# A change to a kernel

A Trainium2 kernel in raw Bass. Each change is traced through the code before it is run; then its result is given, and at the end why.

## The inputs

From the reference program:

~~~python
kernel_name = 'mk_seq_preln_d1_jaxref_r8_09df77'
_drawn_inputs = setup_inputs
def setup_inputs(seed: int=0):
    np.random.seed(seed)
    _w = jnp.asarray
    def _L0_attn_setup():
        import jax, jax.numpy as jnp
        import numpy as np
        HIDDEN = 512
        HEADS = 32
        D_K = HIDDEN // HEADS
        key = jax.random.key(seed)
        ks = jax.random.split(key, 5)
        scale = 1.0 / np.sqrt(HIDDEN)
        x = jax.random.normal(ks[0], (2, 256, HIDDEN), dtype=jnp.float32)
        w_q = jax.random.uniform(ks[1], (HIDDEN, HIDDEN), jnp.float32, -scale, scale)
        w_k = jax.random.uniform(ks[2], (HIDDEN, HIDDEN), jnp.float32, -scale, scale)
        w_v = jax.random.uniform(ks[3], (HIDDEN, HIDDEN), jnp.float32, -scale, scale)
        w_o = jax.random.uniform(ks[4], (HIDDEN, HIDDEN), jnp.float32, -scale, scale)
        return {'x': x, 'w_q': w_q, 'w_k': w_k, 'w_v': w_v, 'w_o': w_o}
    _L0_attn_in = _L0_attn_setup()
    def _L0_ffn_setup():
        import jax, jax.numpy as jnp
        import numpy as np
        import math
        SQRT7 = math.sqrt(7.0)
        EPS = 1e-05
        def int4_quant(x):
            beta = jnp.mean(jnp.abs(x), axis=-1, keepdims=True)
            x_q = jnp.clip(jnp.round(x * SQRT7 / (beta + EPS)), -8, 7)
            return x_q * (beta * SQRT7) / SQRT7
        def int8_quant(x):
            gamma = jnp.max(jnp.abs(x), axis=-1, keepdims=True)
            x_q = jnp.clip(jnp.round(x * 127.0 / (gamma + EPS)), -128, 127)
            return x_q * gamma / 127.0
        def bitlinear(x, w, scale):
            w_mean = jnp.mean(jnp.abs(w))
            w_q = jnp.clip(jnp.round(w / (w_mean + EPS)), -1.0, 1.0)
            w_eff = w_q * w_mean * scale
            return jnp.einsum('...i,oi->...o', x, w_eff)
        key = jax.random.key(seed)
        ks = jax.random.split(key, 4)
        H, I = (512, 1376)
        B, S = (2, 256)
        x = jax.random.normal(ks[0], (B, S, H), dtype=jnp.float32)
        w_gate = jax.random.uniform(ks[1], (I, H), jnp.float32, -1.0, 1.0) / np.sqrt(H)
        w_up = jax.random.uniform(ks[2], (I, H), jnp.float32, -1.0, 1.0) / np.sqrt(H)
        w_down = jax.random.uniform(ks[3], (H, I), jnp.float32, -1.0, 1.0) / np.sqrt(I)
        ones = jnp.ones((1,), jnp.float32)
        return {'x': x, 'w_gate': w_gate, 'w_up': w_up, 'w_down': w_down, 's_gate': ones, 's_up': ones, 's_down': ones}
    _L0_ffn_in = _L0_ffn_setup()
    _d = {'L0_attn_x': _L0_attn_in['x'], 'L0_attn_w_q': _L0_attn_in['w_q'], 'L0_attn_w_k': _L0_attn_in['w_k'], 'L0_attn_w_v': _L0_attn_in['w_v'], 'L0_attn_w_o': _L0_attn_in['w_o'], 'L0_ffn_w_gate': _L0_ffn_in['w_gate'], 'L0_ffn_w_up': _L0_ffn_in['w_up'], 'L0_ffn_w_down': _L0_ffn_in['w_down'], 'L0_ffn_s_gate': _L0_ffn_in['s_gate'], 'L0_ffn_s_up': _L0_ffn_in['s_up'], 'L0_ffn_s_down': _L0_ffn_in['s_down']}
    _x0 = _d['L0_attn_x']
    _d['L0_attn_x'] = jax.random.normal(jax.random.fold_in(jax.random.key(seed), 1), (2, 1024, 512), dtype=_x0.dtype)
    del _x0
    return _d
def setup_inputs(seed=0):
    import zlib
    import numpy as np
    out = dict(_drawn_inputs(seed))
    spreads = {}
    factors = {}
    for name, (base, spread) in spreads.items():
        noise = np.random.default_rng([zlib.crc32(name.encode()), seed]).standard_normal(out[name].shape)
        drawn = base * np.exp(spread * noise) if base else spread * noise
        out[name] = jnp.asarray(drawn.astype(out[name].dtype))
    for name, factor in factors.items():
        out[name] = (out[name] * factor).astype(out[name].dtype)
    return out
~~~

## The kernel

This version passes the check below. Parts that the changes do not touch are left out, as marked.

~~~python
from contextlib import ExitStack
import numpy as np
import concourse.bass as bass
from concourse import mybir
ALU = mybir.AluOpType
ACT = mybir.ActivationFunctionType
AX = mybir.AxisListType
F32 = mybir.dt.float32
BF16 = mybir.dt.bfloat16
FP16 = mybir.dt.float16
I32 = mybir.dt.int32
I16 = mybir.dt.int16
P = 128
BATCH, SEQ, HID = 2, 1024, 512
HEADS, DK = 32, 16
INTER = 1376
# ... lines 17 to 25 left out
KT = HID // P
# ... lines 27 to 29 left out
GH = 4
HALF = 512
# ... lines 32 to 36 left out
PAIRS = SH // 2
# ... lines 38 to 42 left out
IT = (INTER + P - 1) // P
ILAST = INTER - (IT - 1) * P
MEAN_BANK = 7
# ... lines 46 to 55 stand in the diff
SUP_ITEMS = 4 * UNIT_ITEMS
JOBS_AHEAD = 6
S_BANKS, T_BANK, T_BANKS, AV_BANK, JOB_BANK = 3, 3, 3, 6, 7
# ... lines 59 to 62 left out
CHUNKS = ((0, 512), (512, 512), (1024, INTER - 1024))
NCH = len(CHUNKS)
WCOL = KT * INTER
DCOL = IT * HID
XRING = 8
TAIL = 16
def build(nc, x, wqT, wkT, wvT, woT, wgT, wuT, wdT, s_gate, s_up, s_down, out):
    ctx = ExitStack()
    with ctx:
        def sb(name, shape, dt):
            return ctx.enter_context(nc.sbuf_tensor(name, shape, dt))
        def sem(name):
            return ctx.enter_context(nc.semaphore(name))
# ... lines 76 to 79 left out
        QK = sb("QK", [P, 2, PAIRS, 2, SEQ], FP16)
        PB = sb("PB", [P, 3, GH, HALF], F32)
# ... lines 82 to 85 left out
        wo = sb("wo", [P, KT, HID], F32)
# ... lines 87 to 93 left out
        ones = sb("ones", [P, P], F32)
# ... lines 95 to 106 left out
        rnorm = sb("rnorm", [P, 3], F32)
        qkscale = sb("qkscale", [P, 3], F32)
# ... lines 109 to 115 stand in the diff
        wfac = sb("wfac", [P, 3], F32)
        gu = sb("gu", [P, 3], F32)
# ... lines 118 to 122 left out
        magic_neg = sb("magic_neg", [P, 1], F32)
# ... lines 124 to 130 left out
        def xin(t):
            if t < 4:
                return PB[:, 0, t]
            if t < BT:
                return XV[:, 3, (t - 4) * HID:(t - 3) * HID]
            return XV[:, 2, (t - BT) * HID:(t - BT + 1) * HID]
        xnr = PB[:, 1]
        tern = [tg[:, :, :].rearrange("p k n -> p (k n)"), tu[:, :, :].rearrange("p k n -> p (k n)"),
                td[:, :, :].rearrange("p k n -> p (k n)")]
        QUARTERS = (INTER, INTER, DCOL // 4)
# ... lines 141 to 150 stand in the diff
        den = qk32[:, :, 0:256]
        xh = XV[:, 0, 0:1024].rearrange("p (s n) -> p s n", s=2)
        att = XV[:, 0, 1024:2048].rearrange("p (s g t) -> p s g t", s=2, g=SPB)
        junk = XV[:, 0, 2048:2560]
        hin = XV[:, 3, 0:2 * INTER].rearrange("p (s n) -> p s n", s=2)
        rel = XV[:, 3, 2 * INTER:2 * INTER + 1024].rearrange("p (s n) -> p s n", s=2)
        xr = wqk[:, :, :, :, :].rearrange("p a b k n -> p (a b k n)").bitcast(F32).rearrange("p (t n) -> p t n", t=XRING)
        outt = PB[:, 1, 0:2]
# ... lines 159 to 162 left out
        qiT = PB[:, 2].rearrange("p h n -> p (h n)").bitcast(BF16)[:, 0:2 * IT * P].rearrange(
            "p (s k t) -> p s k t", s=2, k=IT)
        wraw = [t[:, :, :].rearrange("p k n -> p (k n)").bitcast(F32)[:, 0:KT * HID].rearrange("p (k n) -> p k n", k=KT)
                for t in (td, tu)] + [wo[:, :, :]]
        wv = PB[:, 2].rearrange("p h n -> p (h n)").bitcast(FP16).rearrange("p (a k n) -> p a k n", a=2, k=KT)
# ... lines 168 to 170 left out
        ps = ctx.enter_context(nc.psum_tensor("ps", [P, 8, 512], F32))
        x_in = [sem(f"x_in{r}") for r in range(TILES)]
        s_in, wo_in = sem("s_in"), sem("wo_in")
        raw_in = [[sem(f"raw_in{w}_{h}") for h in range(2)] for w in range(3)]
        consts, ident_ok, id_zero = sem("consts"), sem("ident_ok"), sem("id_zero")
        bn_step, stats, var_ok, rs_ready = sem("bn_step"), sem("stats"), sem("var_ok"), sem("rs_ready")
        xn_ready, xt_psum, xt_copy = sem("xn_ready"), sem("xt_psum"), sem("xt_copy")
        v_psum, v_copy = sem("v_psum"), sem("v_copy")
        w_abs, w_tot, w_psum, w_fac, w_step = sem("w_abs"), sem("w_tot"), sem("w_psum"), sem("w_fac"), sem("w_step")
        w_round, w_tern = ([sem(f"{name}{w}") for w in range(3)] for name in ("w_round", "w_tern"))
        s_psum3 = sem("s_psum3")
        job_psum, job_copy, job_split, spl_step = sem("job_psum"), sem("job_copy"), sem("job_split"), sem("spl_step")
# ... lines 183 to 187 left out
        w_high, w_low, xl_ready, v_back = sem("w_high"), sem("w_low"), sem("xl_ready"), sem("v_back")
        vg_ready, vg_ones = sem("vg_ready"), sem("vg_ones")
# ... lines 190 to 205 left out
        hmx_ready, hw_ready, agu_ready, gu_step, magic_set = (sem("hmx_ready"), sem("hw_ready"), sem("agu_ready"),
                                                              sem("gu_step"), sem("magic_set"))
        qt_psum, qt_copy, d_psum, o_ready = sem("qt_psum"), sem("qt_copy"), sem("d_psum"), sem("o_ready")
        out_done = [sem(f"out_done{r}") for r in range(4)]
        scal_ok, down_zero, waits_carried = sem("scal_ok"), sem("down_zero"), sem("waits_carried")
        block = ctx.enter_context(nc.Block())
        def own_wait(eng, semaphore, value):
            eng.wait_ge(semaphore, value)
            eng.sem_inc(waits_carried, 1)
# ... lines 215 to 238 left out
        def job_in(unit):
            n = unit + JOBS_AHEAD
            return n if 0 <= unit and n < JOBS else None
        def tile_bank(t):
            return t % 4 if t < BT else 6 + t % 2
        def pe_tile_transpose(pe, t):
            pe.wait_ge(xn_ready, t + 1)
            back = 4 if t < BT else 2
            if t == BT:
                pe.wait_ge(job_copy, JOBS_AHEAD)
# ... lines 249 to 251 left out
            for k in range(KT):
                last = nc.tensor.transpose(ps[:, tile_bank(t), k * P:(k + 1) * P], xnr[:, t % 4, k * P:(k + 1) * P], ident[:])
            last.then_inc(xt_psum, 1)
        PRODUCTS = ((0, 0), (0, 1), (1, 0))
        def pe_tile_values(pe, t, k):
            if k == 0:
                if t == 0:
                    pe.wait_ge(w_low, 3)
# ... lines 260 to 265 left out
            for m, (a, b) in enumerate(PRODUCTS):
                last = nc.tensor.matmul(ps[:, 4 + t % 2, :], xparts[t // BT][:, a, k, t % BT * P:(t % BT + 1) * P],
# ... lines 268 to 277 stand in the diff
            nc.tensor.matmul(ps[:, NORM_BANK[w], w:w + 1], ones[:], sqsum[:, w:w + 1], start=True, stop=True)\
                .then_inc(wn_psum, 1)
        def pe_job(pe, n, m):
            sup, qk, half = job_of(n)
            k, (a, b) = m // 3, PRODUCTS[m % 3]
            if m == 0:
                if n >= JOBS_AHEAD:
                    pe.wait_ge(job_copy, n)
                    pe.wait_ge(w_low, 5)
                    if n == JOBS_AHEAD:
                        pe.wait_ge(rows_used, 1)
                    if n - JOBS_AHEAD in WEIGHT_MEANS:
                        pe.wait_ge(w_step, 3 * WEIGHT_MEANS.index(n - JOBS_AHEAD) + 1)
                else:
                    pe.wait_ge(w_low, 2 - qk)
                    pe.wait_ge(xt_copy, 4 + 4 * half)
                    pe.wait_ge(xl_ready, 4 + 4 * half)
                    if n >= 2:
                        pe.wait_ge(job_copy, n - 1)
# ... lines 297 to 302 left out
        def pe_scores(pe, sup, unit, k):
            qt, p, side, kh = item_of(k)
            set_, half = unit // 2, unit % 2
            at = item_at(sup, unit, k)
            if k == 0:
                if unit == 0:
                    pe.wait_ge(k_stack, sup * 64 + 64)
                if unit < 2:
                    pe.wait_ge(q_stack[half], sup * 64 + 64)
# ... lines 312 to 331 left out
        def pe_max_rows(pe, unit):
# ... lines 333 to 338 left out
            dst = ps[0:2 * GH, rows_bank(unit), :].bitcast(FP16)
# ... lines 340 to 343 left out
        def pe_scoresT(pe, sup, step, i):
            unit, kt = step // KEYT, step % KEYT
            set_, half = unit // 2, unit % 2
            side, p = i % 2, i // 2
            place = tile_place(sup * 4 + unit, kt, i)
            if kt == 0 and i == 0:
                pe.wait_ge(nm_in[half], sup * 64 + 32 * (set_ + 2))
# ... lines 351 to 356 stand in the diff
                             QK[rows, sup % 2, 2 * set_ + p, 1, kt * P:(kt + 1) * P],
                             QK[rows, sup % 2, 2 * set_ + p, 0, half * HALF:(half + 1) * HALF],
                             start=True, stop=True).then_inc(st_psum, 1)
        def pe_av(pe, sup, step):
# ... lines 361 to 363 left out
            if kt == 0:
                if unit % 2 == 0:
                    pe.wait_ge(vg_ready, sup * 2 + (set_ + 1))
                if at > 0:
                    pe.wait_ge(os_copy, at)
            for h in range(GH):
                last = nc.tensor.matmul(ps[32 * h:32 * h + 32, AV_BANK, :], Vg[:, set_, kt, h, :],
                                        PB[:, (sup * STEPS + step) % 3, h, :], start=(kt == 0), stop=(kt == KEYT - 1))
# ... lines 372 to 546 left out
        def _(pe):
# ... lines 548 to 557 left out
            for n in range(JOBS_AHEAD):
# ... lines 559 to 564 left out
                if n == 3:
                    pe.wait_ge(s_in, 48)
                    nc.tensor.matmul(ps[:, 4, 0:3], ones[0:1, :], srow[:], start=True, stop=True).then_inc(s_psum3, 1)
# ... lines 568 to 573 left out
            for t in range(TILES):
# ... lines 575 to 577 left out
                for k in range(KT):
                    pe_tile_values(pe, t, k)
                    if k % 2 == 1:
# ... lines 581 to 586 stand in the diff
            pe.wait_ge(s_used, SUP_ITEMS * SUPERS)
# ... lines 588 to 594 stand in the diff
                if tile_at(p):
                    pe_gate_up(pe, p, 0)
# ... lines 597 to 607 left out
        def act_tile_copy(act, t):
            b = t // BT
            act.wait_ge(xt_psum, t + 1)
            nc.scalar.activation(xparts[b][:, 0, :, t % BT * P:(t % BT + 1) * P],
                                 ps[:, tile_bank(t), :].rearrange("p (k t) -> p k t", k=KT), ACT.Copy, scale=X_SCALE)\
                .then_inc(xt_copy, 1)
        def act_value_copy(act, t):
# ... lines 615 to 617 left out
            nc.scalar.activation(XV[:, 3 - t // BT, t % BT * HID:(t % BT + 1) * HID], ps[:, 4 + t % 2, :], ACT.Copy,
                                 scale=vback[:, 1:2])\
                .then_inc(v_copy, 1)
        def act_job(act, n):
            act.wait_ge(job_psum, n + 1)
            if n >= 2:
                act.wait_ge(job_split, n - 1)
            nc.scalar.activation(qk32[:, n % 2, :], ps[:, job_bank(n), :], ACT.Copy,
                                 scale=1.0 / (X_SCALE * W_SCALE)).then_inc(job_copy, 1)
        def act_squares(act, w):
            act.wait_ge(wn_in[w], 16)
            nc.scalar.activation(wpart[w][:, 0].bitcast(BF16), wraw[w], ACT.Square, accum_out=sqsum[:, w:w + 1])\
                .then_inc(wn_sum, 1)
        def act_weights(act, w, c, n):
            act.wait_ge(wn_scale, CHAIN.index(w) + 1)
# ... lines 633 to 650 stand in the diff
            at = sup * STEPS + step
            act.wait_ge(st_psum, n + 1)
            if i == 0 and at >= 3:
                act.wait_ge(av_done, at - 2)
            nc.scalar.activation(PB[:, at % 3, i, :], ps[:, tile_bank_of(tile_place(sup * 4 + step // KEYT, step % KEYT, i)), :],
                                 ACT.Exp, scale=exp_reg).then_inc(probs, 1)
        def act_sums(act, at):
            act.wait_ge(av_done, KEYT * (at + 1))
            act.wait_ge(os_out[at % 2], 16 * (at // 2 + 1))
            nc.scalar.activation(OS[:, at % 2, :], ps[:, AV_BANK, :], ACT.Copy).then_inc(os_copy, 1)
        def act_rows(act, at):
            act.wait_ge(rows_psum, at + 1)
            act.wait_ge(nm_in[at % 2], 32 * (at // 2 + 1))
            nc.scalar.activation(nmT[:, at % 2, :], ps[0:2 * GH, rows_bank(at), :].bitcast(FP16)[:, 0:HALF],
                                 ACT.Copy).then_inc(rows_used, 1)
        def act_superunit(act, sup, last):
            for step in range(STEPS):
                at, r = sup * 4 + step // KEYT, step % KEYT
# ... lines 669 to 674 stand in the diff
                    act_sums(act, at - 1)
# ... lines 676 to 687 stand in the diff
                act_sums(act, UNITS - 1)
        def act_abs_x(act, t):
# ... lines 690 to 694 left out
            nc.scalar.activation(junk, xh[:, t % 2, :], ACT.Abs, scale=1.0 / HID,
                                 accum_out=bsum[:, t % 4:t % 4 + 1]).then_inc(x_abs, 1)
        def act_xq_copy(act, t):
# ... lines 698 to 700 left out
            nc.scalar.activation(xqT[:, t % 2].rearrange("p k t -> p (k t)"), ps[:, 1, :].bitcast(I16)[:, 0:HID],
                                 ACT.Copy, bias=-INT_BIAS).then_inc(xq_copy, 1)
# ... lines 703 to 715 left out
        def act_inner_copy(act, t):
# ... lines 717 to 722 left out
            nc.scalar.activation(qiT[0:ILAST, t % 2, 10, :], src[0:ILAST, 6 * P:7 * P],
                                 ACT.Copy, bias=-INT_BIAS).then_inc(qt_copy, 1)
            act.wait_ge(qt_psum, t * 2 + 2)
            nc.scalar.activation(qiT[:, t % 2, 0:8, :].rearrange("p k t -> p (k t)"), ps[:, 6, :].bitcast(I16),
                                 ACT.Copy, bias=-INT_BIAS).then_inc(qt_copy, 1)
        @block.scalar
        def _(act):
# ... lines 730 to 744 left out
            act_weights(act, 2, 0, HID)
# ... lines 746 to 751 left out
            for t in range(TILES):
                if t in EARLY_TRANSPOSES:
# ... lines 754 to 767 stand in the diff
                act_gate(act, p, 1)
                if tile_at(p - 1):
# ... lines 770 to 782 left out
        def dve_stats(dve, j):
            dve.wait_ge(bn_step, j * 4 + 4)
            if j > 0:
                dve.wait_ge(xn_ready, j * 4)
# ... lines 787 to 789 left out
        def dve_normalise(dve, t):
# ... lines 791 to 795 left out
            nc.vector.tensor_scalar(xnr[:, t % 4, :], xin(t), bag[:, t % 4, 0:1], rstd[:, t % 4:t % 4 + 1],
                                    ALU.subtract, ALU.mult).then_inc(xn_ready, 1)
        def dve_tiles(dve, j):
            for r in range(4):
                dve_bn(dve, j * 4 + r)
            dve_stats(dve, j)
# ... lines 802 to 812 stand in the diff
            nc.vector.tensor_tensor(wfac[:, w:w + 1], scal[:, w:w + 1], wmean[:, w:w + 1], ALU.mult)\
                .then_inc(w_step, 1)
            dve.wait_ge(w_step, 3 * w + 3)
            nc.vector.reciprocal(wrec[:, w:w + 1], wrec[:, w:w + 1]).then_inc(w_fac, 1)
        def dve_total_squares(dve, w):
            c = CHAIN.index(w)
            dve.wait_ge(wn_psum, c + 1)
            nc.vector.tensor_scalar(sqtot[:, w:w + 1], ps[:, NORM_BANK[w], w:w + 1], 1e-30, None, ALU.max).then_inc(wn_tot, 1)
        def dve_scales(dve, w):
# ... lines 822 to 824 left out
            nc.vector.tensor_scalar(own, rnorm[:, w:w + 1], HALF_RANGE / float(np.sqrt(HID)), None, ALU.mult)\
# ... lines 826 to 829 left out
            nc.vector.tensor_scalar(wscale[:, w:w + 1], own, W_SCALE, None, ALU.mult).then_inc(wn_scale, 1)
        def dve_exp_scale(dve):
            nc.vector.tensor_tensor(expscale[:, 0:1], qkscale[:, 0:1], qkscale[:, 1:2], ALU.mult).then_inc(wn_step, 1)
# ... lines 833 to 837 left out
        def dve_v_back(dve):
            dve.wait_ge(wn_scale, 3)
            nc.vector.tensor_scalar(vback[:, 0:1], wscale[:, 2:3], X_SCALE, None, ALU.mult).then_inc(wn_step, 1)
            dve.wait_ge(wn_step, 9)
            nc.vector.reciprocal(vback[:, 1:2], vback[:, 0:1]).then_inc(v_back, 1)
        def dve_weights(dve, w, c, n, order):
            dve.wait_ge(w_high, order)
            nc.vector.scalar_tensor_tensor(out=wpart[w][:, 1, :, c:c + n], in0=wraw[w][:, :, c:c + n], scalar=wscale[:, w:w + 1],
                                           in1=wpart[w][:, 0, :, c:c + n], op0=ALU.mult, op1=ALU.subtract).then_inc(w_low, 1)
        def dve_tile_rest(dve, t):
            dve.wait_ge(xt_copy, t + 1)
            high = xparts[t // BT][:, 0, :, t % BT * P:(t % BT + 1) * P]
            nc.vector.scalar_tensor_tensor(out=xparts[t // BT][:, 1, :, t % BT * P:(t % BT + 1) * P],
                                           in0=ps[:, tile_bank(t), :].rearrange("p (k t) -> p k t", k=KT), scalar=X_SCALE,
                                           in1=high, op0=ALU.mult, op1=ALU.subtract).then_inc(xl_ready, 1)
        def dve_max(dve, sup, unit, k):
# ... lines 854 to 860 left out
            nc.vector.tensor_reduce(mx[:, v % 2, idx, kh:kh + 1], ps[:, at % S_BANKS, :], AX.X, ALU.max).then_inc(s_used, 1)
            if k == UNIT_ITEMS - 1:
# ... lines 863 to 865 left out
                nc.vector.tensor_reduce(nm[:, v % 2, :], mx[:, v % 2, :, :], AX.X, ALU.max, negate=True).then_inc(nm_ready, 1)
        def dve_superunit(dve, sup, last):
            for step in range(STEPS):
                at, r = sup * 4 + step // KEYT, step % KEYT
                if at in WEIGHT_MEANS:
                    if r == 0:
                        dve_total(dve, WEIGHT_MEANS.index(at))
                    if r == 1:
                        dve_factor(dve, WEIGHT_MEANS.index(at))
# ... lines 875 to 881 left out
        def dve_tail(dve):
            nc.vector.tensor_scalar(wfd[:], wfac[:, 2:3], 1.0 / 127.0, None, ALU.mult).then_inc(scal_ok, 1)
            dve.wait_ge(scal_ok, 2)
            nc.vector.tensor_copy(gu[:, 0:2], wfac[:, 0:2]).then_inc(gu_step, 1)
            nc.vector.tensor_scalar(gu[:, 2:3], wfac[:, 1:2], -1.0, None, ALU.mult).then_inc(gu_step, 1)
            dve.wait_ge(gu_step, 2)
            nc.vector.tensor_tensor(gu[:, 2:3], gu[:, 2:3], wfac[:, 1:2], ALU.max).then_inc(gu_step, 1)
            dve.wait_ge(gu_step, 3)
            for t in range(BT):
# ... lines 891 to 897 stand in the diff
                    dve_quant(dve, t - 4)
        def dve_reciprocal(dve, b):
            dve.wait_ge(den_in[b], 16)
            nc.vector.reciprocal(den[:, b, :], den[:, b, :]).then_inc(den_rec, 1)
        def dve_x2(dve, t):
# ... lines 903 to 905 left out
            nc.vector.tensor_tensor(xs, ps[:, out_bank(t), :], xs, ALU.add).then_inc(x2_ready, 1)
# ... lines 907 to 915 left out
        def dve_quant(dve, t):
# ... lines 917 to 920 left out
            nc.vector.tensor_scalar(bq[:, s, 0:1], mean, frstd[:, t:t + 1], Q_EPS, ALU.mult, ALU.add).then_inc(q_step, 1)
# ... lines 922 to 924 left out
            nc.vector.tensor_scalar(agu[:, s, :], gu[:], mean, frstd[:, t:t + 1], ALU.mult, ALU.mult).then_inc(agu_ready, 1)
# ... lines 926 to 931 left out
            nc.vector.tensor_scalar(xh[:, s, :], xh[:, s, :], bq[:, s, 2:3], MAGIC16, ALU.mult, ALU.add).then_inc(q_step, 1)
# ... lines 933 to 935 left out
        def dve_inner(dve, t, c):
# ... lines 937 to 942 left out
            nc.vector.tensor_tensor(chunk, ps[:, 4 + n % 2, 0:width], rel[:, n % 2, 0:width], ALU.mult).then_inc(h_ready, 1)
# ... lines 944 to 946 left out
        def dve_inner_scale(dve, t):
# ... lines 948 to 953 left out
            nc.vector.tensor_reduce(top, hmx[:, s, 0:NCH], AX.X, ALU.max).then_inc(hm_step, 1)
            dve.wait_ge(hm_step, n + 1)
            nc.vector.tensor_scalar(h[:, 0:1], top, agu[:, s, 2:3], Q_EPS, ALU.mult, ALU.add).then_inc(hm_step, 1)
            nc.vector.tensor_scalar(h[:, 3:4], top, agu[:, s, 2:3], wfd[:, 0:1], ALU.mult, ALU.mult).then_inc(hw_ready, 1)
# ... lines 958 to 960 left out
            nc.vector.tensor_scalar(h[:, 2:3], h[:, 1:2], agu[:, s, 1:2], 127.0, ALU.mult, ALU.mult).then_inc(hs_ready, 1)
        def dve_out(dve, t):
# ... lines 963 to 966 left out
            nc.vector.scalar_tensor_tensor(out=outt[:, t % 2, :], in0=ps[:, 7, :], scalar=hm[:, t % 2, 3:4],
                                           in1=xr[:, t % XRING, :], op0=ALU.mult, op1=ALU.add).then_inc(o_ready, 1)
# ... lines 969 to 971 left out
        def _(dve):
# ... lines 973 to 1009 left out
            nc.vector.tensor_copy(scal[:], ps[:, 4, 0:3]).then_inc(scal_ok, 1)
# ... lines 1011 to 1014 left out
            for k in range(4 * AHEAD):
# ... lines 1016 to 1021 left out
                if k in (15, 19, 23, 27):
                    t = 8 + (k - 15) // 2
                    dve_tile_rest(dve, t)
                    dve_tile_rest(dve, t + 1)
                    if t < 12:
                        dve_normalise(dve, t + 4)
# ... lines 1028 to 1033 stand in the diff
                if tile_at(p - 2):
                    dve_out(dve, p - 2)
                if p >= 1 and tile_at(p + 1):
# ... lines 1037 to 1047 left out
        def cast(out_, in_):
            return nc.gpsimd.tensor_scalar(out_, in_, 1.0, 0.0, ALU.mult, ALU.add)
        def pool_split_job(pool, n):
            s = n % 2
            own_wait(pool, job_copy, n + 1)
            if n >= 2:
                own_wait(pool, parts_out[s], 32 * (n // 2))
            cast(spl[:, s, 0, :], qk32[:, s, :]).then_inc(spl_step, 1)
            own_wait(pool, spl_step, n + 1)
            nc.gpsimd.tensor_tensor(spl[:, s, 1, :], qk32[:, s, :], spl[:, s, 0, :], ALU.subtract).then_inc(job_split, 1)
        def pool_split_max(pool, sup, unit):
            s = unit % 2
            n = sup * 12 + unit * 3
            own_wait(pool, nm_ready, sup * 4 + (unit + 1))
            if sup * 4 + unit >= 1:
                own_wait(pool, rows_psum, sup * 4 + unit)
# ... lines 1064 to 1067 left out
            nc.gpsimd.tensor_scalar(high, v, 1.0 / AUX_HIGH, 0.0, ALU.mult, ALU.add).then_inc(nm_step, 1)
            own_wait(pool, nm_step, n + 1)
            nc.gpsimd.tensor_scalar(w, high, AUX_HIGH, 0.0, ALU.mult, ALU.add).then_inc(nm_step, 1)
            own_wait(pool, nm_step, n + 2)
            nc.gpsimd.tensor_tensor(w, v, w, ALU.subtract).then_inc(nm_step, 1)
            own_wait(pool, nm_step, n + 3)
            nc.gpsimd.tensor_scalar(low, w, 1.0 / AUX_LOW, 0.0, ALU.mult, ALU.add).then_inc(nm_parts, 1)
        def pool_values(pool, sup, set_, batch, group):
# ... lines 1076 to 1079 left out
                src = flat[:, bass.ds((1 - batch) * 4096, 4096)].rearrange("p (k n) -> p k n", k=KEYT)
            src = src[:, :, bass.ds(group * P + set_ * 64, 64)].rearrange("p k (h d) -> p k h d", h=GH)
            nc.gpsimd.tensor_copy(Vg[:, set_, :, :, 0:DK], src).then_inc(vg_ready, 1)
# ... lines 1083 to 1089 stand in the diff
                at = sup * 4 + step // KEYT
                if at + 1 < UNITS:
                    pool_split_max(pool, (at + 1) // 4, (at + 1) % 4)
                if job_in(at - 1):
                    pool_split_job(pool, job_in(at - 1))
                if step == 0:
                    own_wait(pool, av_done, sup * STEPS)
                    pool_values(pool, sup, 1, batch, group)
                if step == 2 * KEYT and not last:
                    own_wait(pool, av_done, sup * STEPS + 16)
                    pool_values(pool, sup + 1, 0, nbatch, ngroup)
# ... lines 1101 to 1113 stand in the diff
            b, at = t // BT, t % BT * P
            if t == 0:
# ... lines 1116 to 1122 stand in the diff
            if t >= 2:
                own_wait(pool, o_psum, t - 1)
            nc.gpsimd.tensor_tensor(att[:, t % 2, :, :], num[b][:, :, at:at + P], rdn[:, b, :, at:at + P], ALU.mult)\
                .then_inc(att_ready, 1)
        def pool_rstd(pool, t):
            r = t % 4
            own_wait(pool, f_stats, t + 1)
            nc.gpsimd.tensor_scalar(vpe[:, r:r + 1], fbag[:, t, 1:2], LN_EPS, 1.0, ALU.add, ALU.mult).then_inc(f_var, 1)
            own_wait(pool, f_var, t + 1)
            nc.gpsimd.tensor_tensor(frstd[:, t:t + 1], vpe[:, r:r + 1], expo[:, r:r + 1], ALU.pow).then_inc(f_rs, 1)
        @block.gpsimd
        def _(pool):
# ... lines 1135 to 1140 left out
            g.memset(ones[:], 1.0).then_inc(consts, 1)
            g.memset(magic[:], MAGIC).then_inc(consts, 1)
            g.memset(magic16[:], MAGIC16).then_inc(magic_set, 1)
            g.memset(magic_neg[:], -MAGIC).then_inc(magic_set, 1)
            pool.wait_ge(consts, 1)
            def rstds(j):
                own_wait(pool, stats, j + 1)
                if not first(j, 1):
                    own_wait(pool, xn_ready, j * 4)
                g.tensor_scalar(vpe[:], bag[:, :, 1], LN_EPS, 1.0, ALU.add, ALU.mult).then_inc(var_ok, 1)
                own_wait(pool, var_ok, j + 1)
# ... lines 1152 to 1163 left out
            def norm_root(w):
                own_wait(pool, wn_tot, CHAIN.index(w) + 1)
# ... lines 1166 to 1176 left out
            own_wait(pool, vg_ones, 1)
            own_wait(pool, v_copy, BT)
# ... lines 1179 to 1184 stand in the diff
            for t in range(TILES):
                pool_rstd(pool, t)
                if t + 2 < TILES:
                    pool_att(pool, t + 2)
        def sp_parts_out(sp, n):
            sup, qk, half = job_of(n)
            sp.wait_ge(job_split, n + 1)
            for part in range(2):
                dst = parts_d[sup, qk, :, part, :, half * HALF:(half + 1) * HALF]
                sp.dma_start(dst, spl[:, n % 2, part, :]).then_inc(parts_out[n % 2], 16)
        def sp_stack(sp, sup, qk, start, n, landed):
            heads = parts_d[sup, qk].rearrange("(p s) a d t -> s (a d) p t", s=2)
            for side in range(2):
                at = side * SIDE
                high, both = heads[side, 0:DK, :, start:start + n], heads[side, :, :, start:start + n]
                for first_row, src in ((0, high), (DK, both)) if qk == 0 else ((0, both), (2 * DK, high)):
                    rows = src.shape[0]
                    sp.dma_start(QK[at + first_row:at + first_row + rows, sup % 2, :, qk, start:start + n], src)\
# ... lines 1203 to 1209 left out
        def sp_stack_q(sp, sup, half):
            sp.wait_ge(parts_out[half], sup * 64 + 64)
# ... lines 1212 to 1219 left out
        def sp_max_rows(sp, at):
            sup, unit = at // 4, at % 4
            set_, half = unit // 2, unit % 2
            sp.wait_ge(rows_used, at + 1)
            for side in range(2):
                row = side * SIDE + ROWS
                sp.dma_start(QK[row:row + 2, sup % 2, 2 * set_:2 * set_ + 2, 0, half * HALF:(half + 1) * HALF],
                             nmT[side * GH:(side + 1) * GH, at % 2, :]).then_inc(nm_in[half], 16)
        def sp_sums_out(sp, at):
            unit, batch, group = at % 4, at // 4 // SPB, at // 4 % SPB
            gl, half = unit // 2, unit % 2
# ... lines 1231 to 1233 left out
        def sp_superunit(sp, sup, last):
            for unit in range(4):
                at = sup * 4 + unit
                n = job_in(at - 1)
# ... lines 1238 to 1241 left out
                if at + 1 < UNITS:
                    sp_max_rows(sp, at + 1)
# ... lines 1244 to 1251 left out
                        sp_rdn_in(sp, 0)
                if at == UNITS - 5:
# ... lines 1254 to 1260 stand in the diff
                sp_sums_out(sp, UNITS - 1)
        def sp_den_in(sp, b):
# ... lines 1263 to 1274 left out
        def sp_tail_loads(sp):
            sp.wait_ge(job_split, 4 * SUPERS)
# ... lines 1277 to 1280 left out
            for g in range(SPB):
                sp.dma_start(wo[:, g, :], woT[g * P:(g + 1) * P, :].rearrange("(h d) n -> d h n", d=DK)).then_inc(wo_in, 16)
        def sp_residual_loads(sp):
            for t in range(XRING):
# ... lines 1285 to 1300 stand in the diff
            landed = raw_in[2][h]
            k0, off = c0 // HID, c0 % HID
            dst, src_k, c = XV[:, s, 0:half], k0, 0
            if off:
                sp.dma_start(dst[:, 0:HID - off], w[:, k0, off:HID]).then_inc(landed, 16)
                c, src_k = HID - off, k0 + 1
            n = min((half - c) // HID, IT - 1 - src_k)
            sp.dma_start(dst[:, c:c + n * HID].rearrange("p (k n) -> p k n", n=HID), w[:, src_k:src_k + n, :])\
                .then_inc(landed, 16)
            c, src_k = c + n * HID, src_k + n
            if src_k < IT - 1:
                sp.dma_start(dst[:, c:half], w[:, src_k, 0:half - c]).then_inc(landed, 16)
            else:
                sp.dma_start(dst[0:ILAST, c:half], wdT[(IT - 1) * P:, :]).then_inc(landed, 16)
        @block.sync
        def _(sp):
# ... lines 1317 to 1339 left out
            for n in (2, 3):
                sp_parts_out(sp, n)
# ... lines 1342 to 1349 stand in the diff
                sp.wait_ge(os_out[r], 32 * SUPERS + 16)
            sp_den_in(sp, 1)
# ... lines 1352 to 1362 left out
_WEIGHTS = {"wqT": "L0_attn_w_q", "wkT": "L0_attn_w_k", "wvT": "L0_attn_w_v", "woT": "L0_attn_w_o",
            "wgT": "L0_ffn_w_gate", "wuT": "L0_ffn_w_up", "wdT": "L0_ffn_w_down"}
# ... lines 1365 to 1381 left out
~~~

## The check

Each version is built for the chip and then run in the instruction-level simulator with its race detector on. The run must end, and the outputs must be finite and agree with the reference within bounds. A version can fail by a data race, a semaphore race, a deadlock, NaN or inf, wrong values, a read of memory that it has not written, or a refusal by the build. The simulator fills memory that was never written with NaN and refuses most reads of bytes that still belong to an earlier tile.

## Change 1, to the kernel above

~~~diff
--- before.py
+++ after.py
@@ -46,10 +46,12 @@
 LATE = 1
 ROWS_AT = 1
 UNIT_TILES = 4 * KEYT + 1
-WEIGHT_LOADS = (13, 18, 23)
-WEIGHT_SUMS = (14, 19, 24)
-WEIGHT_MEANS = (16, 21, 26)
-WEIGHT_ROUNDS = (17, 22, 27)
+PIECES = 16
+WEIGHT_LOADS = (None, 13, 20)
+WEIGHT_SUMS = (None, 14, 21)
+WEIGHT_MEANS = (None, 17, 24)
+WEIGHT_ROUNDS = (None, 17, 24)
+WEIGHT_SIGNS = (None, 18, 25)
 JOBS = 4 * SUPERS
 UNITS = 4 * SUPERS
 UNIT_ITEMS = 32
@@ -109,7 +111,7 @@
         wscale = sb("wscale", [P, 3], F32)
         vback = sb("vback", [P, 2], F32)
         expscale = sb("expscale", [P, 3], F32)
-        wsum = sb("wsum", [P, 3, 4], F32)
+        wsum = sb("wsum", [P, 3, PIECES], F32)
         wtot = sb("wtot", [P, 3], F32)
         wmean = sb("wmean", [P, 3], F32)
         wrec = sb("wrec", [P, 3], F32)
@@ -141,10 +143,17 @@
         DQ = DCOL // 4
         def raw(w, q):
             n = QUARTERS[w]
+            if w == 0 and q < 2:
+                return QK[:, 1].rearrange("p q h t -> p (q h t)").bitcast(F32)[:, q * n:(q + 1) * n]
+            if w == 0:
+                return (wo[:, :, :], PB[:, 0])[q - 2].rearrange("p k n -> p (k n)")[:, 0:n]
             return XV[:, (0, 3)[q // 2], q % 2 * n:(q % 2 + 1) * n]
         def ternq(w, q):
             n = (WCOL, WCOL, DCOL)[w] // 4
             return tern[w][:, q * n:(q + 1) * n]
+        def piece(view, w, m):
+            n = QUARTERS[w] // 4
+            return view(w, m // 4)[:, m % 4 * n:(m % 4 + 1) * n]
         num = [XV[:, 1, :].rearrange("p (g t) -> p g t", g=SPB), XV[:, 2, :].rearrange("p (g t) -> p g t", g=SPB)]
         rdn = QK[:, :, :, :, :].rearrange("p s q h t -> p (s q h t)").bitcast(F32).rearrange(
             "p (b g t) -> p b g t", b=BATCH, g=SPB)
@@ -268,10 +277,13 @@
                                         wv[:, b, k, :], start=(k == 0 and m == 0), stop=(k == KT - 1 and m == 2))
             if k == KT - 1:
                 last.then_inc(v_psum, 1)
+        def mean_bank(w):
+            return MEAN_BANK if w else 3
         def pe_mean(pe, w):
             pe.wait_ge(w_tot, w + 1)
-            pe.wait_ge(job_copy, WEIGHT_MEANS[w] + JOBS_AHEAD)
-            nc.tensor.matmul(ps[:, MEAN_BANK, 8 * w:8 * w + 1], ones[:], wtot[:, w:w + 1], start=True, stop=True)\
+            if w > 0:
+                pe.wait_ge(job_copy, min(JOBS, WEIGHT_MEANS[w] + JOBS_AHEAD))
+            nc.tensor.matmul(ps[:, mean_bank(w), 8 * w:8 * w + 1], ones[:], wtot[:, w:w + 1], start=True, stop=True)\
                 .then_inc(w_psum, 1)
         def pe_norm(pe, w):
             pe.wait_ge(wn_sum, CHAIN.index(w) + 1)
@@ -351,6 +363,7 @@
                 if sup == 0 and unit == 0:
                     pe.wait_ge(aux_in, 128)
                     pe.wait_ge(v_copy, TILES)
+                    pe.wait_ge(w_fac, 1)
             pe_tile_free(pe, place)
             rows = slice(side * SIDE, side * SIDE + AUG)
             nc.tensor.matmul(ps[:, tile_bank_of(place), :],
@@ -581,6 +594,8 @@
                         item = items(2)
                         if item == 44:
                             pe_max_rows(pe, 0)
+                if t == 9:
+                    pe_mean(pe, 0)
             for sup in range(SUPERS):
                 pe_superunit(pe, sup, sup == SUPERS - 1)
             pe.wait_ge(os_copy, UNITS)
@@ -588,7 +603,7 @@
             pe.wait_ge(rows_used, UNITS)
             pe.wait_ge(x2_ready, BT)
             for w in range(3):
-                pe.wait_ge(w_tern[w], 4)
+                pe.wait_ge(w_tern[w], PIECES if w else 4)
             pe.wait_ge(w_fac, 3)
             pe_xq_transpose(pe, 0)
             for p in range(TILES + 1):
@@ -633,18 +648,37 @@
             act.wait_ge(wn_sum, CHAIN.index(w) + 1)
             nc.scalar.activation(wpart[w][:, 0, :, c:c + n], wraw[w][:, :, c:c + n], ACT.Copy, scale=wscale[:, w:w + 1])\
                 .then_inc(w_high, 1)
-        def act_abs(act, w, q):
-            act.wait_ge(raw_in[w][q // 2], 48 if (w, q // 2) == (2, 1) else 32)
-            if w > 0 and q == 0:
-                act.wait_ge(w_low, 5)
-            if w == 2 and q == 3:
+        def act_abs(act, w, m):
+            half = m // (PIECES // 2)
+            if m % (PIECES // 2) == 0:
+                act.wait_ge(raw_in[w][half], 48 if (w, half) == (2, 1) else 32)
+                if m == 0:
+                    act.wait_ge(w_low, 5)
+            if w == 2 and m == 12:
                 act.wait_ge(down_zero, 1)
-            nc.scalar.activation(ternq(w, q), raw(w, q), ACT.Abs, accum_out=wsum[:, w, q:q + 1]).then_inc(w_abs, 1)
-        def act_ternary(act, w, q):
-            if w == 0 and q == 0:
-                act.wait_ge(magic_set, 2)
-            act.wait_ge(w_round[w], q + 1)
-            nc.scalar.activation(ternq(w, q), raw(w, q), ACT.Sign, bias=magic_neg[:]).then_inc(w_tern[w], 1)
+            nc.scalar.activation(piece(ternq, w, m), piece(raw, w, m), ACT.Abs, accum_out=wsum[:, w, m:m + 1]).then_inc(w_abs, 1)
+        def act_abs_gate(act, q):
+            if q % 2 == 0:
+                act.wait_ge(raw_in[0][q // 2], 32)
+                act.wait_ge(w_low, 3)
+            nc.scalar.activation(ternq(0, q), raw(0, q), ACT.Abs, accum_out=wsum[:, 0, q:q + 1]).then_inc(w_abs, 1)
+        def act_ternary_gate(act, q):
+            act.wait_ge(magic_set, 2)
+            act.wait_ge(w_round[0], q + 1)
+            nc.scalar.activation(ternq(0, q), raw(0, q), ACT.Sign, bias=magic_neg[:]).then_inc(w_tern[0], 1)
+        def act_ternary(act, w, m):
+            act.wait_ge(w_round[w], m // 4 + 1)
+            nc.scalar.activation(piece(ternq, w, m), piece(raw, w, m), ACT.Sign, bias=magic_neg[:]).then_inc(w_tern[w], 1)
+        def act_pieces(act, at, r):
+            if r < 2:
+                return
+            for w in (1, 2):
+                m = 6 * (at - WEIGHT_SUMS[w]) + r - 2
+                if 0 <= m < PIECES:
+                    act_abs(act, w, m)
+                m = 6 * (at - WEIGHT_SIGNS[w]) + r - 2
+                if 0 <= m < PIECES:
+                    act_ternary(act, w, m)
         exp_reg = nc.scalar.alloc_register("exp_reg")
         def act_exp(act, sup, step, i):
             n = sup * 4 * STEPS + 4 * step + i
@@ -669,6 +703,7 @@
                 if r == 0 and job_in(at - 1):
                     act_job(act, job_in(at - 1))
                 act_exp(act, sup, step, 0)
+                act_pieces(act, at, r)
                 act_exp(act, sup, step, 1)
                 act_exp(act, sup, step, 2)
                 if r == 0 and at > 0:
@@ -676,12 +711,6 @@
                 act_exp(act, sup, step, 3)
                 if r == 1 and at + 1 < UNITS:
                     act_rows(act, at + 1)
-                if r in (4, 6):
-                    for w in range(3):
-                        if at - WEIGHT_SUMS[w] in (0, 1):
-                            act_abs(act, w, 2 * (at - WEIGHT_SUMS[w]) + r // 6)
-                        if at - WEIGHT_ROUNDS[w] in (0, 1):
-                            act_ternary(act, w, 2 * (at - WEIGHT_ROUNDS[w]) + r // 6)
                 if last and step in (22, 24):
                     act_abs_x(act, (step - 22) // 2)
             if last:
@@ -754,14 +783,19 @@
                     for n in range(2):
                         act_tile_copy(act, EARLY_TRANSPOSES[t] + n)
                 act_value_copy(act, t)
+                if t in (0, 1, 2, 3):
+                    act_abs_gate(act, t)
+                if t in (11, 12, 13, 14):
+                    act_ternary_gate(act, t - 11)
                 if t == 11:
                     act_rows(act, 0)
             act.wait_ge(es_ready, 1)
+            act.wait_ge(w_tern[0], 4)
             act.reg_load(exp_reg, expscale[0:1, 2:3].bitcast(I32))
             for sup in range(SUPERS):
                 act_superunit(act, sup, sup == SUPERS - 1)
             for w in range(3):
-                act.wait_ge(w_tern[w], 4)
+                act.wait_ge(w_tern[w], PIECES if w else 4)
             act_xq_copy(act, 0)
             for p in range(TILES):
                 act_gate(act, p, 0)
@@ -802,11 +836,11 @@
             for r in range(4):
                 dve_normalise(dve, j * 4 + r)
         def dve_total(dve, w):
-            dve.wait_ge(w_abs, 4 * w + 4)
-            nc.vector.reduce_sum(wtot[:, w:w + 1], wsum[:, w, :], AX.X).then_inc(w_tot, 1)
+            dve.wait_ge(w_abs, 4 + PIECES * w)
+            nc.vector.reduce_sum(wtot[:, w:w + 1], wsum[:, w, 0:PIECES if w else 4], AX.X).then_inc(w_tot, 1)
         def dve_factor(dve, w):
             dve.wait_ge(w_psum, w + 1)
-            nc.vector.tensor_scalar(wmean[:, w:w + 1], ps[:, MEAN_BANK, 8 * w:8 * w + 1], 1.0 / (INTER * HID), None, ALU.mult)\
+            nc.vector.tensor_scalar(wmean[:, w:w + 1], ps[:, mean_bank(w), 8 * w:8 * w + 1], 1.0 / (INTER * HID), None, ALU.mult)\
                 .then_inc(w_step, 1)
             dve.wait_ge(w_step, 3 * w + 1)
             nc.vector.tensor_scalar(wrec[:, w:w + 1], wmean[:, w:w + 1], Q_EPS, None, ALU.add).then_inc(w_step, 1)
@@ -891,7 +925,7 @@
                 dve_x2(dve, t)
                 if t == 1:
                     for w in range(3):
-                        dve.wait_ge(w_tern[w], 4)
+                        dve.wait_ge(w_tern[w], PIECES if w else 4)
                     dve_centre(dve, 0)
                     dve_centre(dve, 1)
                 if t in (4, 5):
@@ -1028,6 +1062,9 @@
                         dve_normalise(dve, t + 5)
                 if k == 33:
                     dve_weights(dve, 0, 256, 256, 5)
+                    dve_total(dve, 0)
+                if k == 41:
+                    dve_factor(dve, 0)
             for sup in range(SUPERS):
                 dve_superunit(dve, sup, sup == SUPERS - 1)
             for p in range(TILES + 2):
@@ -1083,7 +1120,7 @@
         def pool_round(pool, w, q):
             if q == 0:
                 own_wait(pool, w_fac, w + 1)
-            own_wait(pool, w_abs, 4 * w + 4)
+            own_wait(pool, w_abs, 4 + PIECES * w)
             nc.gpsimd.tensor_scalar(raw(w, q), raw(w, q), wrec[:, w:w + 1], MAGIC, ALU.mult, ALU.add).then_inc(w_round[w], 1)
         def pool_superunit(pool, sup, batch, group, nbatch, ngroup, last):
             for step in range(0, STEPS, KEYT):
@@ -1101,13 +1138,13 @@
                 if at == UNITS - 3:
                     pool_att(pool, 0)
                     pool_att(pool, 1)
-                for w in range(3):
+                for w in (1, 2):
                     if at - WEIGHT_ROUNDS[w] in (0, 1):
                         for q in range(2 * (at - WEIGHT_ROUNDS[w]), 2 * (at - WEIGHT_ROUNDS[w]) + 2):
                             pool_round(pool, w, q)
-                if at == WEIGHT_ROUNDS[1] + 2:
-                    own_wait(pool, w_tern[1], 4)
-                    own_wait(pool, vg_ready, 2 * (at // 4) + 2)
+                if at == WEIGHT_SIGNS[1] + 3:
+                    own_wait(pool, w_tern[1], PIECES)
+                    own_wait(pool, job_split, job_in(at - 1) + 1)
                     nc.gpsimd.memset(XV[ILAST:P, 3, 2 * DQ - HID:2 * DQ], 0.0).then_inc(down_zero, 1)
                     pool.wait_ge(down_zero, 1)
         def pool_att(pool, t):
@@ -1116,7 +1153,7 @@
                 pool.wait_ge(num_in[0], 16)
                 pool.wait_ge(rdn_in[0], 64)
                 for w in range(3):
-                    pool.wait_ge(w_tern[w], 4)
+                    pool.wait_ge(w_tern[w], PIECES if w else 4)
             if t == BT:
                 pool.wait_ge(num_in[1], 16)
                 pool.wait_ge(rdn_in[1], 64)
@@ -1179,6 +1216,8 @@
             pool_values(pool, 0, 0, 0, 0)
             own_wait(pool, vg_ready, 1)
             pool_split_max(pool, 0, 0)
+            for q in range(4):
+                pool_round(pool, 0, q)
             own_wait(pool, v_copy, TILES)
             for sup in range(SUPERS):
                 pool_superunit(pool, sup, sup // SPB, sup % SPB, (sup + 1) // SPB, (sup + 1) % SPB, sup == SUPERS - 1)
@@ -1254,7 +1293,7 @@
                     sp_tail_loads(sp)
                 if at == UNITS - 3:
                     sp_residual_loads(sp)
-                for w in range(3):
+                for w in (1, 2):
                     if at - WEIGHT_LOADS[w] in (0, 1):
                         sp_weight_half(sp, w, at - WEIGHT_LOADS[w])
             if last:
@@ -1285,16 +1324,21 @@
                 sp.dma_start(xr[:, t, :], x[t * P:(t + 1) * P, :]).then_inc(xr_in[t], 16)
         def sp_weight_half(sp, w, h):
             if w == 0:
+                if h == 1:
+                    sp.wait_ge(w_low, 3)
+                    sp.wait_ge(xn_ready, 4)
+                for q in (2 * h, 2 * h + 1):
+                    sp.dma_start(raw(0, q), wgT[q * P:(q + 1) * P, :]).then_inc(raw_in[0][h], 16)
+                return
+            if w == 1:
                 if h == 0:
                     sp.wait_ge(job_psum, 4 * SPB)
                 else:
                     sp.wait_ge(vg_ready, 2 * SPB)
-            else:
-                sp.wait_ge(w_tern[w - 1], 2 * h + 2)
-            if w < 2:
                 for q in (2 * h, 2 * h + 1):
-                    sp.dma_start(raw(w, q), (wgT, wuT)[w][q * P:(q + 1) * P, :]).then_inc(raw_in[w][h], 16)
+                    sp.dma_start(raw(1, q), wuT[q * P:(q + 1) * P, :]).then_inc(raw_in[1][h], 16)
                 return
+            sp.wait_ge(w_tern[1], PIECES // 2 * (h + 1))
             w = wdT[0:(IT - 1) * P, :].rearrange("(k p) n -> p k n", p=P)
             half = 2 * DQ
             s, c0 = ((0, 0), (3, half))[h]
@@ -1342,8 +1386,11 @@
                 sp_stack_q(sp, 0, n - 2)
             sp_parts_out(sp, 4)
             sp_parts_out(sp, 5)
+            sp_weight_half(sp, 0, 0)
+            sp_weight_half(sp, 0, 1)
+            sp_max_rows(sp, 0)
+            sp.wait_ge(w_tern[0], 4)
             sp_aux_rows(sp, 1)
-            sp_max_rows(sp, 0)
             for sup in range(SUPERS):
                 sp_superunit(sp, sup, sup == SUPERS - 1)
             for r in range(2):
~~~

### Trace

1. Hunks in order:
- The schedule tuples become `(None, ...)` for gate, up moves to units 13–20, down to units 20–27. `PIECES = 16` and `WEIGHT_SIGNS` are new.
- `wsum` grows to `[P, 3, 16]`.
- `raw(0, q)` now lies in `QK[:, 1]`, `wo` and `PB[:, 0]`. `piece` is new.
- `mean_bank(0)` is PSUM bank 3, and `pe_mean(pe, 0)` moves after values of t = 9.
- The first `pe_scoresT` adds a wait on `w_fac`.
- ACT works up and down in sixteenths through `act_pieces`, and gate in quarters inside the value loop.
- DVE does total 0 at k = 33 and factor 0 at k = 41.
- Pool rounds gate after `pool_split_max(0, 0)`. `down_zero` moves to unit 21.
- SP loads gate early and puts `sp_aux_rows(sp, 1)` behind `w_tern[0] >= 4`.
- End waits become 4, 16, 16.

2. Counts of `w_abs`. Gate gives 4, up brings 20, down 36. `dve_total` and `pool_round` wait for `4 + PIECES * w` = 4, 20, 36. ACT alone increments, in that order, so the counts agree. `reduce_sum` reads 4 columns for gate and 16 for the others. `accum_out=wsum[:, w, m:m + 1]` writes each of them.

3. Trips of `act_pieces` for w = 1. Unit 14 with r 2..7 gives m 0..5, unit 15 gives 6..11, and unit 16 gives 12..15 at r 2..5. The total comes at unit 17. Signs: unit 18 m 0..5 waits for `w_round[1]` up to 2 (Pool, unit 17). Unit 19 m 6..11 waits for up to 3 and unit 20 m 12..15 for 4 (Pool, unit 18). For w = 2: sums at 21–23, mean at 24, rounds at 24–25, signs at 25–27. Each producer stands at an earlier unit, or in the same unit on another engine that does not wait for that step. `pool_att(pool, 0)` at unit 29 finds 16.

4. Piece geometry. QUARTERS 1376 gives n = 344, and DCOL // 4 = 1408 gives n = 352. Four pieces tile a quarter exactly. Both views use the same offset, since WCOL // 4 = 1376.

5. Could down land on up data still in use? Half 0 in XV slot 0 waits for `w_tern[1] >= 8`, which covers pieces 0..7, quarters 0 and 1. Half 1 in slot 3 waits for 16. The sign is the last reader of each and follows Pool's round. SP at unit 21 waits for ACT unit 20, r = 5. By then SP has already issued `sp_max_rows` for unit 22, so ACT's unit 20 needs nothing behind that wait.

6. The zeroing. The memset covers partitions 96..127, columns 2304..2816 of slot 3. SP writes only `dst[0:ILAST, ...]` there, so the two are disjoint. Down piece 14 (2112..2464) is the first to touch those columns, and ACT waits for `down_zero` at m = 12. Pool waits for `w_tern[1]` 16 and for `job_split` 27, which `job_in(20)` = 26 of the same unit has already issued. No cycle.

7. Means 1 and 2 in bank 7. `pe_mean(1)` waits for `job_copy` 23, so job 22 has been copied. Job 23 waits for `w_step` 3 * 1 + 1 = 4, the read of the mean. For w = 2 the values are 30 and 7, with job 30. `index` still gives 1 and 2 because of the leading None. The call in `pe_superunit` is left out. The printed DVE code uses `at in WEIGHT_MEANS`, which tolerates None.

8. New homes of gate. `QK[:, 1]` holds 4096 fp32 per partition by the shape of `QK` (PAIRS = 4), and 2752 are used. `wo` and `PB[:, 0]` hold 2048 each against 1376. Who owns these bytes earlier? `wo` is `wraw[2]`, the value weights, and SP waits for `w_low` 3. PE waits for the same count before the first value product, so v is among the first three. DVE's read follows ACT's by `w_high`. `PB[:, 0]` holds x tiles 0..3, and `xn_ready` 4 closes their last read. `QK[:, 1]` gets its first printed use from `sp_aux_rows(sp, 1)`, now later. Memsets in left-out lines cannot be checked.

9. Who reuses them? ACT's first exp writes `PB[:, 0]` after ACT's own `w_tern[0]` 4 wait. SP writes sup 1 rows of `QK` and later `wo` after its own wait for 4. Pool's in-place rounds come before the signs through `w_round[0]`. All three are ordered. `tg`, written early now, is not among the `wraw` views, which use td, tu and wo. Its allocation is left out.

10. Bank 3 at t = 9. Scores use banks 0..2, values 4 and 5, and transposes from t = 8 on banks 6 and 7. The last transpose in bank 3 was t = 7. Job 1 (half 1) waits for `xt_copy` 8 and `xl_ready` 8 on PE, so both readers of that transpose are finished. Afterwards `T_BANK = 3` is reused by the first scoresT, which waits for `w_fac` 1, behind the mean read. `rows_bank(0)` is left out. Job 6, whose bank is 7, waits for `rows_used` 1, which points to bank 7.

11. Deadlock in the prologue? ACT at t = 0 waits for the gate DMA, which SP issues after parts 4 and 5, whose jobs precede the t loop on PE. At the end of t = 9 PE waits for `w_tot` 1, which DVE gives after k = 33. With `items(2)` twice per tile, PE has issued 40 items by then, so 34 exist. `dve_weights(..., 5)` at k = 33 needs ACT's fifth `w_high`, in lines left out. Item 37 would already stall PE inside t = 9 on that DVE step, so the passing order must place it earlier.

12. Next, DVE factor at k = 41 needs item 41, issued at t = 10, k = 1. Values 10 need only ACT copies before it. ACT at t = 11 waits for `w_round[0]` 1. Pool needs `nm_ready` 1 (k = 31), `w_fac` 1 and `w_abs` 4, none behind ACT's t = 11. `act_rows(0)` follows, then SP's `rows_used` 1, then `w_tern[0]` 4 at t = 14. PE's `aux_in` 128 in unit 0 comes after. The chain closes without a cycle. Item 44's row transpose needs Pool's split, which stands before the rounds.

13. Operands. Pool touches SBUF only. The gate mean is one fp32 column with `start=True`. `raw_in[0][h]` gets two DMAs, 32. `magic_set` 2 is waited for before the gate signs. `wsum` grows by 144 bytes.

14. Weighing. No count, byte range or order disagrees. The riskiest new access is gate's DMA into `PB[:, 0]` and `wo`, closed by `sp.wait_ge(xn_ready, 4)` and `sp.wait_ge(w_low, 3)`. Next is bank 3, closed by `pe.wait_ge(w_fac, 1)`. What remains is early use of `QK[:, 1]` or `tg` in unseen lines. The forecast is a pass.

Verdict before the run: it passes the check (chance of passing: 79 in 100).

### Result

The version passed the check.

## Why change 1 passed

A near version failed with a data race:

~~~text
RaceCondition: Serialization hazard (Pool instruction with Q7 core 6 writing SBUF partitions 96-111 then Pool instruction with Q7 core 0 writing SBUF partitions 96-111): the earlier instruction is Pool instruction #196 and engine Pool is only synchronized with Pool instructions through #195 when the current instruction issues; two Q7 cores both reading, or both writing, the same 16 SBUF partitions at the same time can corrupt data and hang the Pool engine (seen on trn2 hardware). Make the Pool engine wait for the earlier instruction's completion before it issues the current one.
Earlier instruction:
[cut]
~~~

From that version to this one:

~~~diff
--- before.py
+++ after.py
@@ -1145,5 +1145,5 @@
                 if at == WEIGHT_SIGNS[1] + 3:
                     own_wait(pool, w_tern[1], PIECES)
-                    own_wait(pool, vg_ready, 2 * (at // 4) + 2)
+                    own_wait(pool, job_split, job_in(at - 1) + 1)
                     nc.gpsimd.memset(XV[ILAST:P, 3, 2 * DQ - HID:2 * DQ], 0.0).then_inc(down_zero, 1)
                     pool.wait_ge(down_zero, 1)
~~~

The easiest place to break is Pool's `nc.gpsimd.memset(XV[ILAST:P, 3, 2 * DQ - HID:2 * DQ], 0.0)`. `ILAST` is 96, so its core 0 writes partitions 96 to 111. A Pool instruction that starts at partition 0 writes those with core 6, which is the pair of cores in the message.

The change moves the memset from unit 24 to unit 21. In the passing kernel, unit 24 began superunit 6. `pool_values` ran there at `step == 0`, after the split job, and brought `vg_ready` to 14, exactly `2 * (at // 4) + 2`. That wait covered the last Pool compute instruction.

At unit 21 neither `pool_values` call runs, and no `pool_round` does. The last Pool compute instruction is the `tensor_tensor` of `pool_split_job` for job 26. The old formula asks for `vg_ready` 12, already reached at the start of superunit 5, so it leaves that instruction open. The message says synchronised through #195 with #196 still open. The message names no code, but #196 fits that `tensor_tensor`: `own_wait(pool, spl_step, n + 1)` had already covered the cast before it, and the one changed line, which waits for its completion, removes the fault.

`own_wait(pool, job_split, job_in(at - 1) + 1)` asks for 27, its own completion. The rule on two cores comes from the message. The Trainium skill's GPSIMD reference supports it: consecutive Pool instructions are no barrier between Q7 cores.

The trace in hindsight. Step 6 reached the deciding line and its right number, 27, but used it only to rule out a cycle ("No cycle"). It checked the memset against SP's rows, never against the Pool instruction before it, so the main risk was left unasked. The other reasons, on counts, reuse of gate's buffers and bank 3, agree with the printed code. Steps 10 to 12 rested on left-out lines: `job_of`, `rows_bank`, the items schedule and the fifth `w_high`. Step 8 left early users of `QK[:, 1]` open and inferred from PE's wait that v is among the first three. The pass settles these doubts for the simulator only; a run on a chip is not run. The trace named no second fault.

To carry over. When a Pool instruction that starts at a nonzero partition is moved, find the Pool compute instruction now just before it and check that the wait names that one's completion. A wait formula that covered the old neighbour may already be met at the new place.
